# A change to a kernel

A Trainium2 kernel in Tile for eight cores. Each change is traced through the code before it is run; then its result is given, and at the end why.

## The inputs

From the reference program:

~~~python
kernel_name = 'mk_prb_d1_jaxref_r4_77c99b'
~~~

The reference program's inputs, by name, type and shape, before any split over the cores:

~~~text
L0_attn_x: bfloat16 [8, 512, 256]
L0_attn_Wqkv: bfloat16 [256, 768]
L0_attn_bqkv: bfloat16 [768]
L0_attn_Wout: bfloat16 [256, 256]
L0_attn_bout: bfloat16 [256]
L0_ffn_router_w: bfloat16 [256, 8]
L0_ffn_router_b: bfloat16 [8]
L0_ffn_w1: bfloat16 [8, 256, 1024]
L0_ffn_b1: bfloat16 [8, 1024]
L0_ffn_w2: bfloat16 [8, 1024, 256]
L0_ffn_b2: bfloat16 [8, 256]
~~~

## The kernel

This version passes the check below. Parts that the changes do not touch are left out, as marked.

~~~python
import numpy as np
import concourse.bass as bass
import concourse.tile as tile
from concourse import mybir
from concourse.libnrt import (
    PhysicalAddress,
    get_dma_mask_from_physical,
    logical_to_physical_core_id,
)
from concourse.kernels.custom_comms.operand import DstId, remote_transfer
F32 = mybir.dt.float32
BF = mybir.dt.bfloat16
U32 = mybir.dt.uint32
U16 = mybir.dt.uint16
I32 = mybir.dt.int32
F16 = mybir.dt.float16
AF = mybir.ActivationFunctionType
OP = mybir.AluOpType
AX = mybir.AxisListType
# ... lines 20 to 26 stand in the diff
def kernel(tc, ins, outs):
    nc = tc.nc
    x = ins["L0_attn_x"]
    wqkv, bqkv = ins["L0_attn_Wqkv"], ins["L0_attn_bqkv"]
    wout, bout = ins["L0_attn_Wout"], ins["L0_attn_bout"]
    rw, rb = ins["L0_ffn_router_w"], ins["L0_ffn_router_b"]
    w1, b1, w2, b2 = ins["L0_ffn_w1"], ins["L0_ffn_b1"], ins["L0_ffn_w2"], ins["L0_ffn_b2"]
# ... lines 34 to 43 left out
    early = [("ident", np.eye(128)), ("hm", hm), ("iota8", e8), ("e256", 256 * e8), ("c256", 1536 - 256 * e8)]
# ... lines 45 to 54 left out
    with tc.sbuf_pool(name="sb", bufs=1) as sb, tc.psum_pool(name="ps", bufs=1) as psp:
        tab = {}
        def table(name, arrays):
            t_ = sb.tile([128, sum(a.shape[1] for _, a in arrays)], F16, name=name)
            d_ = nc.inline_tensor(np.concatenate([a.astype(np.float16) for _, a in arrays], 1))
            nc.sync.dma_start(out=t_[:], in_=d_[:])
            o = 0
            for n_, a in arrays:
                tab[n_] = t_[:, o : o + a.shape[1]]
                o += a.shape[1]
        xt = sb.tile([128, 4, 256], BF, name="xt")
# ... lines 66 to 68 left out
        table("early", early)
        wq_s = sb.tile([128, 2, 768], BF, name="wq_s")
        nc.sync.dma_start(out=wq_s[:], in_=wqkv[:, :].rearrange("(k p) n -> p k n", p=128))
        rw_s = sb.tile([128, 2, 8], BF, name="rw_s")
        nc.sync.dma_start(out=rw_s[:], in_=rw[:, :].rearrange("(k p) n -> p k n", p=128))
        brow = sb.tile([70, 128], BF, name="brow")
        nc.sync.dma_start(out=brow[0:6, :], in_=bqkv[:].rearrange("(c p) -> c p", p=128))
        nc.sync.dma_start(out=brow[6:70, :], in_=b1[:, :].rearrange("e (c p) -> (e c) p", p=128))
        rbb_s = sb.tile([128, 8], BF, name="rbb_s")
        nc.sync.dma_start(out=rbb_s[:], in_=rb[:].unsqueeze(0).broadcast_to([128, 8]))
        table("late", late)
        w1t = sb.tile([128, NE, 2, 1024], BF, name="w1t")
        w2t = sb.tile([128, NE, 8, 256], BF, name="w2t")
        wo_s = sb.tile([128, 2, 256], BF, name="wo_s")
        b29 = sb.tile([9, 256], BF, name="b29")
        bo_s = sb.tile([1, 256], BF, name="bo_s")
        for e in range(NE):
            nc.sync.dma_start(out=w1t[:, e], in_=w1[e].rearrange("(k p) h -> p k h", p=128))
            nc.sync.dma_start(out=w2t[:, e], in_=w2[e].rearrange("(c p) d -> p c d", p=128))
            if e == 1:
# ... lines 89 to 94 stand in the diff
        for _ in range(11):
            nc.tensor.matmul(pw[:], wz[:, 0:128], wz[:], start=True, stop=True)
        xn = sb.tile([128, 4, 256], BF, name="xn")
        st = sb.tile([128, 4, 6], F32, name="st")
        mv = sb.tile([128, 4, 2], F32, name="mv")
        rstd = sb.tile([128, 4], F32, name="rstd")
        epst = sb.tile([128, 1], F32, name="epst")
        nc.vector.memset(epst[:], 1e-5)
        for t in range(4):
            nc.vector.bn_stats(st[:, t, :], xt[:, t, :])
            nc.vector.bn_aggr(mv[:, t, :], st[:, t, :])
            if t % 2:
                u = slice(t - 1, t + 1)
                nc.scalar.activation(rstd[:, u], mv[:, u, 1], AF.Ln, bias=epst[:])
                nc.scalar.activation(rstd[:, u], rstd[:, u], AF.Exp, scale=-0.5)
        for t in range(4):
            nc.vector.tensor_scalar(xn[:, t, :], xt[:, t, :], mv[:, t, 0:1], rstd[:, t : t + 1], OP.subtract, OP.mult)
        ones16 = sb.tile([128, 128], F16, name="ones16")
        nc.gpsimd.memset(ones16[:], 1.0)
        onb = sb.tile([128, 128], BF, name="onb")
# ... lines 115 to 117 left out
        Vbd = sb.tile([128, 8, 8, 32], BF, name="Vbd")
        nc.gpsimd.memset(Vbd[:], 0.0)
        identb = sb.tile([128, 128], BF, name="identb")
        nc.gpsimd.tensor_copy(identb[:], tab["ident"])
        hmf = sb.tile([128, 2], F32, name="hmf")
        nc.gpsimd.tensor_copy(hmf[:], tab["hm"])
        xnT = sb.tile([128, 2, 512], BF, name="xnT")
        for k in range(2):
            pt = psp.tile([128, 512], BF, name="pt", tag="a", bufs=2)
            for t in range(4):
                nc.tensor.transpose(pt[:, t * 128 : (t + 1) * 128], xn[:, t, k * 128 : (k + 1) * 128], identb[:])
            if k:
                nc.scalar.copy(xnT[:, k, :], pt[:])
            else:
                nc.vector.tensor_copy(xnT[:, k, :], pt[:])
        aT = sb.tile([128, 2, 512], BF, name="aT")
        qT = sb.tile([128, 2, 512], BF, name="qT")
        Kbd = sb.tile([128, 2, 8, 2, 64], BF, name="Kbd")
        chk = sb.tile([128, 2, 32], F32, name="chk")
        xg = sb.tile([128, NR * W + 4, 2], BF, name="xg")
        ys = []
        for g, (lo, hi) in enumerate(GROUPS):
            ys.append(sb.tile([128, 1 + (hi - lo) * W, 2], BF, name=f"yg{g}"))
            nc.gpsimd.memset(ys[g][:, 0:1, :], 0.0)
        att = sb.tile([128, 4, 256], F32, name="att")
        wo1 = sb.tile([128, 2, 1024], BF, name="wo1")
        wo2 = sb.tile([128, 8, 256], BF, name="wo2")
        pa_cm = tc.psum_pool(name="pa", bufs=1)
        pa = pa_cm.__enter__()
        at_cm = tc.sbuf_pool(name="at", bufs=1)
        at = at_cm.__enter__()
        P = at.tile([128, 2, 4, 8, 192], BF, name="P")
        xi = at.tile([128, 512, 2], BF, name="xi")
        for k in range(2):
            nc.gpsimd.tensor_copy(xi[:, :, k], xnT[:, k, :])
        mlr = sb.tile([128, 2, 64], BF, name="mlr")
        nc.gpsimd.tensor_copy(mlr[:].rearrange("p a b -> p (a b)"), tab["mlr"])
        on32 = sb.tile([128, 32], BF, name="on32")
        nc.gpsimd.tensor_copy(on32[:], tab["on32"])
        nc.gpsimd.memset(P[:, :, :, 0, 0:64], 0.0)
        nc.gpsimd.memset(P[:, :, :, 7, 128:192], 0.0)
        Gb = sb.tile([128, 4, 9], BF, name="Gb")
        nc.gpsimd.memset(Gb[:, :, 0:1], 1.0)
        qkp = {}
        def qk(m, which):
            dst = psp.tile([128, 512], F32, name="pq" if which else "pk", tag="a", bufs=2)
            qkp.setdefault(m, []).append(dst)
            o = 0 if which else 256
            for k in range(2):
                nc.tensor.matmul(
                    dst[:], wq_s[:, k, o + m * 128 : o + (m + 1) * 128], xnT[:, k, :], start=(k == 0), stop=(k == 1)
                )
        def k_out(m, e, eng):
            o_, i_ = Kbd[:, m, :, e, :], qkp[m][0][:].rearrange("p (b c) -> p b c", b=8)
            if eng is nc.scalar:
                nc.scalar.activation(o_, i_, AF.Identity, bias=kb2[:, m, e : e + 1], scale=hmf[:, e : e + 1])
            else:
                nc.vector.tensor_scalar(o_, i_, bcol[:, 2 + m : 3 + m], hmf[:, e : e + 1], OP.add, OP.mult)
        def q_out(m, eng):
            if eng is nc.scalar:
                nc.scalar.activation(qT[:, m, :], qkp[m][1][:], AF.Identity, bias=bcol[:, m : m + 1])
            else:
                nc.vector.tensor_scalar(qT[:, m, :], qkp[m][1][:], bcol[:, m : m + 1], None, OP.add)
        pvs = {}
        def vbd(hh):
            pvs[hh] = psp.tile([128, 4, 8, 16], F32, name="pv", tag="n", bufs=2)
# ... lines 184 to 195 left out
        def v_out(hh, e, copy):
            ps_ = slice(64 * e, 64 * e + 64)
            copy(Vbd[ps_, 4 * hh : 4 * hh + 4, :, 16 * e : 16 * e + 16], pvs[hh][ps_])
        def shaped(ap, sr):
            return ap if sr is None else ap.shape_from_register(sr)
        def win(kb):
            return (64 if kb == 0 else 0), (128 if kb == 7 else 192)
        def scores(m, kc, rr):
            l_ = 64 if kc == 0 else 0
            h_ = 320 if kc == 3 else 384
            s_ = pa.tile([128, 2, 512], F32, name="s_", tag="s", bufs=2)
            for j in range(2):
                kb = 2 * kc + j
                lo, hi = win(kb)
                q0 = 64 * kb - 64 + lo
                for r2 in range(2):
                    r = 2 * rr + r2
                    nc.tensor.matmul(
                        s_[:, r2, j * 192 + lo : j * 192 + hi],
                        Kbd[32 * r : 32 * r + 32, m, kb, :, :],
                        qT[32 * r : 32 * r + 32, m, q0 : q0 + hi - lo],
                        start=True,
                        stop=True,
                    )
            nc.scalar.activation(
                P[:, m, 2 * rr : 2 * rr + 2, 2 * kc : 2 * kc + 2, :].rearrange("p r b c -> p r (b c)")[:, :, l_:h_],
                s_[:, :, l_:h_],
                AF.Exp,
                scale=0.25,
            )
        def mask(m, kc, rr, eng=None):
            pm = P[:, m, 2 * rr : 2 * rr + 2, 2 * kc : 2 * kc + 2, :].rearrange("p r b (s c) -> p r b s c", c=64)[
                :, :, :, 0:3:2, :
            ]
            (eng or nc.vector).tensor_tensor(pm, pm, mlr[:].unsqueeze(1).unsqueeze(1).broadcast_to([128, 2, 2, 2, 64]), OP.mult)
        nd = {}
# ... lines 232 to 238 stand in the diff
                for r in range(4):
                    nc.tensor.matmul(
                        dst[32 * r : 32 * r + 32, q0 : q0 + hi - lo],
                        Vbd[:, kb, 4 * m + r, :] if dst is num else on32[:],
                        P[:, m, r, kb, lo:hi],
                        start=(kb == 0),
                        stop=(kb == 7),
                        skip_group_check=True,
                        tile_position=(0, 32 * r),
                    )
        def divide_log(m):
            nd[m] += [at.tile([128, 512], F32, name="lnd", bufs=2), at.tile([128, 512], F32, name="rec", bufs=2)]
            nc.scalar.activation(nd[m][2][:], nd[m][1][:], AF.Ln)
            nc.scalar.activation(nd[m][3][:], nd[m][2][:], AF.Exp, scale=-1.0)
            nc.sync.dma_start(
                out=chk[:, m, :], in_=nd[m][2][0:128:16, :].rearrange("r (a b) -> r a b", b=32)
            )
        def divide(m):
            nc.vector.tensor_tensor(aT[:, m, :], nd[m][0][:], nd[m][3][:], OP.mult)
        def out_proj(h, dst):
            for t in (2 * h, 2 * h + 1):
                ts_ = slice(t * 128, (t + 1) * 128)
                pd = dst[:, 256 * (t % 2) : 256 * (t % 2) + 256]
                nc.tensor.matmul(pd, GT[:, ts_], b29[:], start=(t % 2 == 0), stop=False, skip_group_check=True)
                for m in range(2):
                    nc.tensor.matmul(
                        pd, aT[:, m, ts_], wo_s[:, m, :], start=False, stop=(m == 1), skip_group_check=True
                    )
            nc.vector.tensor_tensor(
                att[:, 2 * h : 2 * h + 2, :],
                dst.rearrange("p (t d) -> p t d", t=2),
                xt[:, 2 * h : 2 * h + 2, :],
                OP.add,
            )
# ... lines 273 to 279 stand in the diff
                for k in range(2):
                    s_ = sra if k or key in ready else None
                    nc.tensor.matmul(
                        shaped(ph, s_ and s_[0]),
                        w1e(k, c),
                        shaped(xe_[:, :, k], s_ and s_[1]),
                        start=(k == 0),
# ... lines 287 to 300 stand in the diff
                    shaped(d["h"][:, c, :], n_),
# ... lines 302 to 326 stand in the diff
                x=xg[:, W * e : W * e + W, :],
                w1=lambda k, c: w1t[:, e, k, c * 128 : (c + 1) * 128],
                w2=lambda c, i: w2t[:, e, c, i * 128 : (i + 1) * 128],
                b=lambda c: bcol[:, 6 + 8 * e + c : 7 + 8 * e + c],
            )
        def further_weights(j):
            q_ = nc.gpsimd if j else nc.sync
            e_j = q_.value_load(ro[0:1, 3 + j : 4 + j], min_val=0, max_val=NE - 1)
            q_.dma_start(out=wo1[:], in_=w1[bass.ds(e_j, 1)].rearrange("e (k p) h -> p (e k) h", p=128))
# ... lines 336 to 344 stand in the diff
                b=lambda c: bj[:, j, c : c + 1],
            )
        def first(e, cs, tiles, act=(1, 3, 5, 7)):
# ... lines 348 to 362 stand in the diff
            gather(gth[g][:, h], ys[g][:], idx2[:, 64 * g + 32 * h : 64 * g + 32 * h + 33])
        def add(g, t, a_, o_):
            pt2 = psp.tile([128, 2, 256], F32, name="pt2", tag="n", bufs=2)
            for k in range(2):
                q0 = 256 * (t % 2) + 128 * k
                for i in range(2):
                    nc.tensor.matmul(
# ... lines 370 to 379 stand in the diff
                    for t in range(4):
                        b0, b1_ = max(0, 2 * t - 1), min(8, 2 * t + 3)
                        nk = b1_ - b0
                        L = 64 * nk
                        ts_ = slice(128 * t, 128 * t + 128)
                        sf = lt.tile([128, 2, 256], F32, name="sf", bufs=1)
                        for e in range(2):
                            nc.tensor.matmul(
                                phs[e][:, 0:L], qT[rs, m, ts_], Kbd[rs, m, b0:b1_, e, :], start=True, stop=True
                            )
                            nc.scalar.activation(sf[:, e, 0:L], phs[e][:, 0:L], AF.Copy, scale=0.25)
# ... lines 391 to 398 left out
                        nm = lt.tile([128, 2], F32, name="nm", bufs=1)
                        nc.vector.tensor_reduce(nm[:], sv, AX.X, OP.max)
                        nc.vector.tensor_scalar(nm[:], nm[:], -1.0, None, OP.mult)
                        for e in range(2):
                            nc.scalar.activation(sf[:, e, 0:L], sf[:, e, 0:L], AF.Exp, bias=nm[:, e : e + 1])
                        sm = lt.tile([128, 2], F32, name="sm", bufs=1)
                        nc.vector.tensor_reduce(sm[:], sv, AX.X, OP.add)
                        nc.vector.reciprocal(sm[:], sm[:])
                        pn = lt.tile([128, 4, 2, 64], F32, name="pn", bufs=1)
                        for e in range(2):
                            nc.vector.tensor_scalar(
# ... lines 410 to 413 left out
                                OP.mult,
                            )
                        pT = lt.tile([128, 4, 128], BF, name="pT", bufs=1)
                        for i in range(nk):
                            nc.tensor.transpose(
                                phs[2][:, 128 * i : 128 * i + 128], pn[:, i, :, :].rearrange("p e c -> p (e c)"), identf[:]
                            )
                        nc.scalar.copy(pT[:, 0:nk, :], phs[2][:, 0 : 128 * nk].rearrange("p (b c) -> p b c", c=128))
                        for i in range(nk):
                            nc.tensor.matmul(
                                phs[3][rs, 0:128],
                                Vbd[:, b0 + i, 4 * m + r, :],
                                pT[:, i, :],
                                start=(i == 0),
# ... lines 428 to 441 stand in the diff
        with tc.manual_schedule(engines={ET.PE, ET.Activation, ET.DVE, ET.Pool}):
            bcol = sb.tile([128, 70], F32, name="bcol")
            pb = psp.tile([128, 70], BF, name="pb", tag="a", bufs=2)
            nc.tensor.transpose(pb[:], brow[:], identb[0:70, 0:70])
            nc.scalar.copy(bcol[:], pb[:])
            kb2 = sb.tile([128, 2, 2], F32, name="kb2")
            nc.vector.tensor_tensor(
# ... lines 449 to 451 left out
                OP.mult,
            )
            hd = pa.tile([128, 2, 512], F32, name="hd", tag="s", bufs=2)
# ... lines 455 to 460 left out
            qk(0, 0)
            qk(0, 1)
            k_out(0, 0, nc.scalar)
# ... lines 464 to 467 left out
            nc.vector.tensor_tensor(lg[:], pl, rbb_s[:].unsqueeze(1).broadcast_to([128, 4, 8]), OP.add)
# ... lines 469 to 477 left out
            for k in range(2):
                nc.vector.tensor_tensor(
                    oh[:, :, k, :],
                    tab["iota8"].unsqueeze(1).broadcast_to([128, 4, 8]),
# ... lines 482 to 485 left out
            nc.vector.tensor_tensor(msk[:], oh[:, :, 0, :], oh[:, :, 1, :], OP.add)
            pp = hd[:, 1, 0:40].rearrange("p (t e) -> p t e", e=8)
            for t in range(5):
                for u in range(min(t, 3) + 1):
                    nc.tensor.matmul(
                        pp[:, t, :], tab["tri"] if u == t else ones16[:], msk[:, u, :], start=(u == 0), stop=(u == min(t, 3))
                    )
            for hh, e in ((0, 0), (0, 1), (1, 0)):
                v_out(hh, e, nc.scalar.copy)
            k_out(0, 1, nc.vector)
            dm = psp.tile([128, 512], F32, name="dm", tag="a", bufs=2)
            def warm(n):
                nc.tensor.matmul(dm[:, 0:n], wz[:, 0:128], wz[:, 0:n], start=True, stop=True)
            warm(512)
# ... lines 500 to 510 stand in the diff
            nc.vector.tensor_tensor(sl[:], pp[:, 0:4, :], tab["e256"].unsqueeze(1).broadcast_to([128, 4, 8]), OP.add)
            inc = sb.tile([128, 8], F32, name="inc")
            nc.vector.tensor_tensor_scan(inc[:], on8[:], fo[:], 0.0, OP.mult, OP.add)
            prod = sb.tile([128, 4, 2, 16], F32, name="prod")
            nc.vector.tensor_tensor(
                prod[:, :, :, 0:8], oh[:], sl[:].unsqueeze(2).broadcast_to([128, 4, 2, 8]), OP.mult
            )
            oo = sb.tile([128, 8], F32, name="oo")
            nc.vector.scalar_tensor_tensor(oo[:], inc[:], float(W), tab["c256"], OP.mult, OP.add)
            cnt = sb.tile([128, 8], F32, name="cnt")
            nc.vector.tensor_copy(cnt[:], pp[:, 4, :])
            s2 = sb.tile([128, 4, 8], F32, name="s2")
            nc.vector.scalar_tensor_tensor(
                s2[:], pp[:, 0:4, :], W - 0.5, oo[:].unsqueeze(1).broadcast_to([128, 4, 8]), OP.is_gt, OP.mult
            )
            nc.vector.tensor_tensor(
                prod[:, :, :, 8:16], oh[:], s2[:].unsqueeze(2).broadcast_to([128, 4, 2, 8]), OP.mult
            )
            slot = sb.tile([128, 8], I32, name="slot")
            with nc.allow_low_precision("whole numbers below 4096"):
                nc.vector.tensor_reduce(slot[:].rearrange("p (t k) -> p t k", k=2), prod[:], AX.X, OP.add)
            qi = sb.tile([128, 4, 8], I32, name="qi")
# ... lines 533 to 538 left out
            for i in range(2):
                nc.vector.tensor_scalar(B[:, i, :], tab["iota0"][:, 0 : 16 * NR], qf[:, 1, i : i + 1], None, OP.is_equal)
            digit(0, OP.bitwise_and, 15)
            A16 = sb.tile([128, 8, 16], F16, name="A16")
            nc.vector.tensor_tensor(
                A16[:],
                tab["iota0"][:, 0:16].unsqueeze(1).broadcast_to([128, 8, 16]),
                qf[:, 0, :].unsqueeze(2).broadcast_to([128, 8, 16]),
                OP.is_equal,
            )
            A2 = sb.tile([128, 8, 16], F16, name="A2")
            nc.vector.tensor_tensor(
                A2[:].rearrange("p (t k) c -> p t k c", k=2),
                A16[:].rearrange("p (t k) c -> p t k c", k=2),
# ... lines 553 to 588 stand in the diff
            gs = sb.tile([128, 4], F32, name="gs")
            G = sb.tile([128, 4, 8], F32, name="G")
            sel = sb.tile([128, 3, 8], F32, name="sel")
            sn = sb.tile([128, 2, 3, 8], F32, name="sn")
            snr = sb.tile([128, 2, 3], F32, name="snr")
            ro = sb.tile([128, 7], I32, name="ro")
            rs_ = sb.tile([128, 3], I32, name="rs_")
            nvf = sb.tile([128, 3], F32, name="nvf")
            more = sb.tile([128, 1], F32, name="more")
            bj = sb.tile([128, 3, 8], F32, name="bj")
# ... lines 599 to 609 stand in the diff
            rel = sb.tile([128, 3, 8], F16, name="rel")
            sls = sb.tile([128, 24, 8], F16, name="sls")
            idx2 = sb.tile([128, 193], U16, name="idx2")
            nc.gpsimd.memset(idx2[:, 192:193], 0)
            def x_idx0():
                nc.vector.tensor_copy(slf[:], slot[:])
                nc.vector.tensor_scalar(ing[:, 0], slf[:], GROUPS[0][1] * W - 0.5, None, OP.is_lt)
                nc.vector.tensor_scalar(ing[:, 2], slf[:], GROUPS[2][0] * W - 0.5, None, OP.is_gt)
            def x_idx1():
                nc.vector.tensor_tensor(ing[:, 1], ing[:, 0], ing[:, 2], OP.is_equal)
                for g, (lo, _) in enumerate(GROUPS):
                    nc.vector.scalar_tensor_tensor(rel[:, g], slf[:], 1.0 - lo * W, ing[:, g], OP.add, OP.mult)
            def x_idx2():
                nc.vector.tensor_tensor(
                    sls[:],
                    rel[:].rearrange("p g i -> p (g i)").unsqueeze(2).broadcast_to([128, 24, 8]),
                    tab["div16"].unsqueeze(1).broadcast_to([128, 24, 8]),
                    OP.mult,
                )
            def x_idx3():
                pq2 = psp.tile([128, 512], F32, name="pq2", tag="n", bufs=2)[:, 0:192]
                nc.tensor.matmul(pq2, tab["sel16"], sls[:].rearrange("p a b -> p (a b)"), start=True, stop=True)
# ... lines 632 to 650 stand in the diff
                    bcol[:, 6:70].rearrange("p (e c) -> p c e", c=8).unsqueeze(1).broadcast_to([128, 3, 8, 8]),
# ... lines 652 to 659 stand in the diff
            def x_pbo():
                pbo = psp.tile([128, 512], F32, name="pbo", tag="n", bufs=2)[0:1, 0:256]
                for k in range(2):
                    nc.tensor.matmul(pbo, bvb[:, k : k + 1], wo_s[:, k, :], start=(k == 0), stop=(k == 1))
                nc.vector.tensor_tensor(b29[0:1, :], pbo, bo_s[:], OP.add)
            def x_pg():
                pg = psp.tile([128, 512], F32, name="pg", tag="n", bufs=2)[0:9, :]
# ... lines 667 to 706 stand in the diff
                out_proj(h, po[:])
            for e in range(1, NE + 2):
                for q in range(4):
                    if e <= NE:
# ... lines 711 to 752 stand in the diff
            for h in range(2):
                pick(2, h)
            for t in range(4):
# ... lines 756 to 763 stand in the diff
        gather_to_rank0(tc, out, every, mine)
        lt_cm.__exit__(None, None, None)
        pf_cm.__exit__(None, None, None)
def gather_to_rank0(tc, out, every, mine):
    nc = tc.nc
    ov = out[:, :, :].rearrange("r (t p) d -> p t r d", p=128)
    with tc.collective(replica_groups=[list(range(8))], shared_outs=[every[:]], sems=4) as cc:
        for arm in tc.SwitchCoreId([ET.Pool, ET.SP], n=512):
# ... lines 772 to 774 left out
            mask = get_dma_mask_from_physical(arm.pa.phys, dst)
            if rank != 0:
                for t in range(4):
                    cc.remote_dma_fused(
                        [
                            remote_transfer(
                                dst_ids=[DstId(rid=pa.rid, pnc=pa.pnc)],
                                dma_engine_mask=mask,
                                remote_sem=cc.sems[t].sem,
                                src=mine[:, t, :],
# ... lines 785 to 788 left out
            else:
                cc.wait_entry_barrier(synchronizes=[every[:]])
                total = 0
                for r in range(1, 8):
                    src = logical_to_physical_core_id((arm.logical + r) % 128, arm.node_id_4, trn_type="TRN2")
                    total += bin(get_dma_mask_from_physical(src, dst)).count("1")
# ... lines 795 to 798 left out
~~~

## The check

Each version is built for the chip and then run in the instruction-level simulator with its race detector on. The run must end, and the outputs must be finite and agree with the reference within bounds. A version can fail by a data race, a semaphore race, a deadlock, NaN or inf, wrong values, a read of memory that it has not written, or a refusal by the build. The simulator fills memory that was never written with NaN and refuses most reads of bytes that still belong to an earlier tile. Tile gives a tile its slot at its first write; tiles of one tag take their slots in the order in which the code first writes them, while other ready work may be reordered; a deadlock over slots is found when the kernel is built.

## Change 1, to the kernel above

~~~diff
--- before.py
+++ after.py
@@ -20,7 +20,7 @@
 ET = mybir.EngineType
 NE = 8
 W = 256
-GROUPS = ((0, 7), (7, 9), (9, 11))
+GROUPS = ((0, 6), (6, 9), (9, 11))
 NR = 12
 def input_shard_spec():
     return {"L0_attn_x": (("core_a", "core_b", "hbm"), None, None)}
@@ -89,6 +89,10 @@
                 nc.sync.dma_start(out=wo_s[:], in_=wout[:, :].rearrange("(k p) n -> p k n", p=128))
                 nc.sync.dma_start(out=b29[1:9, :], in_=b2[:, :])
                 nc.sync.dma_start(out=bo_s[:], in_=bout[:].unsqueeze(0))
+        steps_ = {
+            eng: {1: q_.to_reg(1), 2: q_.to_reg(2) if eng is ET.PE else None}
+            for eng, q_ in ((ET.PE, nc.tensor), (ET.Activation, nc.scalar), (ET.DVE, nc.vector))
+        }
         wz = sb.tile([128, 512], BF, name="wz")
         nc.vector.memset(wz[:], 0.0)
         pw = psp.tile([128, 512], F32, name="pw", tag="a", bufs=2)
@@ -232,7 +236,7 @@
         def values(m, kb):
             lo, hi = win(kb)
             q0 = 64 * kb - 64 + lo
-            if kb == 0:
+            if m and kb == 0:
                 nd[m] = [psp.tile([128, 512], F32, name=n_, tag="n", bufs=2) for n_ in ("num", "den")]
             num, den = nd[m]
             for dst in (num, den):
@@ -273,7 +277,7 @@
         def gather(dst, src, ix_):
             nc.gpsimd.indirect_copy(dst.bitcast(U32), src.bitcast(U32), ix_, i_know_this_is_slow=True)
         ready = set()
-        def up(cs, hT, tiles, xe_, w1e, bias, sra, act=(1, 2, 4, 5, 7)):
+        def up(cs, hT, tiles, xe_, w1e, bias, sra, act, d):
             for c in cs:
                 key, b_ = tiles(c)
                 ph = b_[:, 0:W]
@@ -287,14 +291,17 @@
                         stop=(k == 1),
                     )
                 ready.add(key)
+                eng = ET.Activation if c in act else ET.DVE
+                sr = d.get(eng, (None,))[0]
+                o_, i_ = shaped(hT[:, c, :], sr), shaped(ph, sr)
                 if c in act:
-                    nc.scalar.activation(hT[:, c, :], ph, AF.Relu, bias=bias(c))
+                    nc.scalar.activation(o_, i_, AF.Relu, bias=bias(c))
                 else:
-                    nc.vector.tensor_scalar(hT[:, c, :], ph, bias(c), 0.0, OP.add, OP.max)
+                    nc.vector.tensor_scalar(o_, i_, bias(c), 0.0, OP.add, OP.max)
         def down(e, i, py):
             d = st_[e]
             for c in range(8):
-                n_ = d["n"][0] if ("y", e % 2, i) in ready or c else None
+                n_ = d[ET.PE][0]
                 nc.tensor.matmul(
                     shaped(py[:, i, :], n_),
                     d["w2"](c, i),
@@ -302,25 +309,32 @@
                     start=(c == 0),
                     stop=(c == 7),
                 )
-            ready.add(("y", e % 2, i))
-        def loads(t_, n, lo, hi):
+        ENG = {ET.PE: nc.tensor, ET.Activation: nc.scalar, ET.DVE: nc.vector}
+        def loads(t_, n, lo, hi, eng=ET.PE):
             _, v = nc.values_load_multi_w_load_instructions(
                 t_[0:1, 0:n],
-                engines=(ET.PE,),
+                engines=(eng,),
                 min_val=lo,
                 max_val=hi,
                 skip_runtime_bounds_check_because="clamped on the vector engine",
             )
             return v
-        def shapes(first, dims):
-            regs = [nc.tensor.shape_register(first + i) for i in range(len(dims))]
-            nc.tensor.move_shape(regs, [[d] for d in dims])
+        def shapes(eng, first, dims):
+            one = steps_[eng][1]
+            regs = [ENG[eng].shape_register(first + i) for i in range(len(dims))]
+            for i in range(0, len(dims), 4):
+                ENG[eng].move_shape(
+                    regs[i : i + 4], [[(steps_[eng][d], n_)] + [(one, one)] * 3 for d, n_ in dims[i : i + 4]]
+                )
             return regs
-        def sizes():
-            v = loads(ri, 8, 1, 256)
-            r = [r for e in range(0, NE, 2) for r in shapes(2 * e, [(1, v[e]), (2, v[e]), (1, v[e + 1]), (2, v[e + 1])])]
-            for e in range(NE):
-                st_[e] = dict(n=(r[2 * e], r[2 * e + 1]))
+        def sizes(eng, es=range(NE)):
+            src, o = (ri, 0) if es[0] < NE else (rs_, NE)
+            src = src[:, es[0] - o : es[-1] + 1 - o]
+            v = loads(src, len(es), 1, 256, eng)
+            dims = (1, 2) if eng is ET.PE else (1,)
+            r = shapes(eng, len(dims) * min(es[0], 8), [(d, v_) for v_ in v for d in dims])
+            for i, e in enumerate(es):
+                st_.setdefault(e, {})[eng] = r[len(dims) * i : len(dims) * (i + 1)]
         st_ = {}
         def expert(e):
             st_[e].update(
@@ -336,9 +350,9 @@
             q_.dma_start(out=wo2[:], in_=w2[bass.ds(e_j, 1)].rearrange("e (c p) d -> p (e c) d", p=128))
         def further(j):
             e = NE + j
-            v = loads(rs_[:, j : j + 1], 1, 1, 256)
-            st_[e] = dict(
-                n=shapes(16, [(1, v[0]), (2, v[0])]),
+            for eng in (ET.PE,) if j else (ET.PE, ET.Activation, ET.DVE):
+                sizes(eng, range(e, e + 1))
+            st_[e].update(
                 x=xg[:, W * e : W * e + W, :],
                 w1=lambda k, c: wo1[:, k, c * 128 : (c + 1) * 128],
                 w2=lambda c, i: wo2[:, c, i * 128 : (i + 1) * 128],
@@ -348,15 +362,15 @@
             d = st_[e]
             if cs[0] == 0:
                 d["h"] = sb.tile([128, 8, W], BF, name="hT", bufs=3)
-            up(cs, d["h"], tiles, d["x"], d["w1"], d["b"], d["n"], act)
-        def y_out(e, py, eng):
+            up(cs, d["h"], tiles, d["x"], d["w1"], d["b"], d[ET.PE], act, d)
+        def y_out(e, py, eng, h=slice(0, 2)):
             g = [lo <= e < hi for lo, hi in GROUPS].index(True)
             o = 1 + W * (e - GROUPS[g][0])
-            o_ = ys[g][:, o : o + W, :].rearrange("p s i -> p i s")
+            o_, py = ys[g][:, o : o + W, :].rearrange("p s i -> p i s")[:, h], py[:, h]
             if eng is nc.scalar:
-                nc.scalar.copy(o_, py[:])
+                nc.scalar.copy(o_, py)
             else:
-                nc.vector.tensor_copy(o_, py[:])
+                nc.vector.tensor_copy(o_, py)
         gth = [sb.tile([128, 2, 516, 2], BF, name=f"gth{g}") for g in range(3)]
         acc = sb.tile([128, 4, 256], F32, name="acc")
         def pick(g, h):
@@ -370,10 +384,13 @@
                         pt2[:, k, 128 * i : 128 * i + 128], gth[g][:, t // 2, q0 : q0 + 128, i], identb[:], start=True, stop=True
                     )
             nc.vector.scalar_tensor_tensor(acc[:, t, :], pt2[:, 0, :], g1[:, t, 0:1], a_[:, t, :], OP.mult, OP.add)
-            nc.vector.scalar_tensor_tensor(o_[:, t, :], pt2[:, 1, :], g1[:, t, 1:2], acc[:, t, :], OP.mult, OP.add)
+            tmp = sb.tile([128, 256], F32, name="tmp", bufs=4)
+            nc.scalar.activation(tmp[:], pt2[:, 1, :], AF.Copy, scale=g1[:, t, 1:2])
+            q_ = nc.vector if g else nc.gpsimd
+            q_.tensor_tensor(o_[:, t, :], acc[:, t, :], tmp[:], OP.add)
         def safe_attention():
             identf = lt.tile([128, 128], F32, name="identf", bufs=1)
-            nc.vector.tensor_copy(identf[:], tab["ident"])
+            nc.gpsimd.tensor_copy(identf[:], tab["ident"])
             for m in range(2):
                 for r in range(4):
                     rs = slice(32 * r, 32 * r + 32)
@@ -428,14 +445,15 @@
                                 stop=(i == nk - 1),
                                 tile_position=(0, 32 * r),
                             )
-                        nc.vector.tensor_copy(aT[rs, m, ts_], phs[3][rs, 0:128])
-        def check():
+                        nc.scalar.copy(aT[rs, m, ts_], phs[3][rs, 0:128])
+        ok1 = sb.tile([128, 1], BF, name="ok1")
+        def check0():
             ok = sb.tile([128, 64], F32, name="ok")
-            ok1 = sb.tile([128, 1], BF, name="ok1")
             ckf = chk[:].rearrange("p m b -> p (m b)")
             nc.vector.tensor_scalar(ok[:], ckf, -41.0, None, OP.is_ge)
             nc.vector.scalar_tensor_tensor(ok[:], ckf, 41.0, ok[:], OP.is_le, OP.mult)
             nc.vector.tensor_reduce(ok1[:], ok[:], AX.X, OP.min)
+        def check1():
             pok = psp.tile([128, 512], F32, name="pok", tag="n", bufs=2)[:, 0:1]
             nc.tensor.matmul(pok, onb[:], ok1[:], start=True, stop=True)
             nc.vector.scalar_tensor_tensor(ro[:, 6:7], pok, 127.5, more[:], OP.is_lt, OP.add)
@@ -500,11 +518,9 @@
             steps = [(m, kc, rr) for m in range(2) for kc in range(4) for rr in range(2)]
             for i in range(4):
                 scores(*steps[i])
-                mask(*steps[i], nc.gpsimd)
-                if i < 2:
-                    warm(384)
-                else:
-                    qk(1, i - 2)
+                if i < 3:
+                    mask(*steps[i], nc.gpsimd)
+                warm(384 if i < 2 else 512)
             fo = sb.tile([128, 8], F32, name="fo")
             nc.vector.tensor_scalar(fo[:], pp[:, 4, :], W + 0.5, None, OP.is_gt)
             sl = sb.tile([128, 4, 8], F32, name="sl")
@@ -553,36 +569,38 @@
                 tab["tok"].unsqueeze(2).unsqueeze(3).broadcast_to([128, 4, 2, 16]),
                 OP.mult,
             )
-            for e in range(2):
-                k_out(1, e, nc.vector)
+            ri = sb.tile([128, 8], I32, name="ri")
+            nc.vector.tensor_scalar(ri[:], cnt[:], 1.0, float(W), OP.max, OP.min)
             for i in range(2, 8):
                 nc.vector.tensor_scalar(B[:, i, :], tab["iota0"][:, 0 : 16 * NR], qf[:, 1, i : i + 1], None, OP.is_equal)
             pij = psp.tile([128, 512], F32, name="pij", tag="n", bufs=2)
             pi, pj = pij[0:16, 0 : 16 * NR], pij[:, 256 : 256 + 16 * NR]
+            warm(512)
             for i in range(8):
                 nc.tensor.matmul(pi, A2[:, i, :], B[:, i, :], start=(i == 0), stop=(i == 7))
                 if i == 1:
                     scores(*steps[4])
                 if i == 5:
                     scores(*steps[5])
-            v_out(1, 1, nc.vector.tensor_copy)
             ix = sb.tile([16, 16 * NR], F16, name="ix")
             nc.vector.tensor_copy(ix[:], pi)
-            mask(*steps[4])
-            scores(*steps[6])
+            qk(1, 0)
             nc.tensor.matmul(pj, tab["rep16"][0:16, :], ix[:], start=True, stop=True)
             idx = sb.tile([128, 16 * NR + 1], U16, name="idx")
             nc.gpsimd.memset(idx[:, 16 * NR :], 0)
             nc.vector.tensor_copy(idx[:, 0 : 16 * NR], pj)
             for c in range(NR // 2):
                 gather(xg[:, 2 * W * c : 2 * W * c + 516, :], xi[:], idx[:, 32 * c : 32 * c + 33])
-            ri = sb.tile([128, 8], I32, name="ri")
-            nc.vector.tensor_scalar(ri[:], cnt[:], 1.0, float(W), OP.max, OP.min)
+            scores(*steps[6])
+            qk(1, 1)
+            k_out(1, 0, nc.vector)
             scores(*steps[7])
             q_out(1, nc.scalar)
-            sizes()
-            for i in (5, 6, 7):
+            k_out(1, 1, nc.scalar)
+            v_out(1, 1, nc.vector.tensor_copy)
+            for i in (3, 4, 5):
                 mask(*steps[i])
+            sizes(ET.PE)
             gd = sb.tile([128, 4], F32, name="gd")
             gt = sb.tile([128, 4], F32, name="gt")
             g1 = sb.tile([128, 4, 2], F32, name="g1")
@@ -599,11 +617,15 @@
             be = sb.tile([128, 3, 8, 8], F32, name="be")
             bvb = sb.tile([128, 2], BF, name="bvb")
             GT = sb.tile([9, 512], BF, name="GT")
-            def x_gates():
+            def x_gate0():
                 nc.vector.tensor_tensor(gd[:], mx[:, :, 1], mx[:, :, 0], OP.subtract)
+            def x_gate1():
                 nc.scalar.activation(gt[:], gd[:], AF.Exp)
+            def x_gate2():
                 nc.vector.tensor_scalar(gs[:], gt[:], 1.0, None, OP.add)
+            def x_gate3():
                 nc.vector.reciprocal(g1[:, :, 0], gs[:])
+            def x_gate4():
                 nc.vector.tensor_tensor(g1[:, :, 1], gt[:], g1[:, :, 0], OP.mult)
             slf = sb.tile([128, 8], F32, name="slf")
             ing = sb.tile([128, 3, 8], F32, name="ing")
@@ -632,19 +654,22 @@
                 nc.vector.tensor_copy(idx2[:, 0:192], pq2)
             def x_exp0():
                 nc.vector.tensor_tensor(oh[:], oh[:], g1[:].unsqueeze(3).broadcast_to([128, 4, 2, 8]), OP.mult)
+            def x_exp1():
                 nc.vector.tensor_tensor(G[:], oh[:, :, 0, :], oh[:, :, 1, :], OP.add)
+            def x_exp2():
                 for j in range(3):
                     nc.vector.scalar_tensor_tensor(sel[:, j, :], inc[:], float(j + 1), fo[:], OP.is_equal, OP.mult)
-            def x_exp1():
+                nc.vector.tensor_scalar(more[:], inc[:, 7:8], 1.5, None, OP.is_gt)
+            def x_exp3():
                 nc.vector.tensor_tensor(sn[:, 0], sel[:], cnt[:].unsqueeze(1).broadcast_to([128, 3, 8]), OP.mult)
                 nc.vector.tensor_tensor(sn[:, 1], sel[:], tab["iota8"].unsqueeze(1).broadcast_to([128, 3, 8]), OP.mult)
+            def x_exp4():
                 nc.vector.tensor_reduce(snr[:], sn[:], AX.X, OP.add)
-            def x_exp2():
+            def x_exp5():
                 nc.vector.tensor_scalar(nvf[:], snr[:, 0, :], -float(W), 1.0, OP.add, OP.max)
+                nc.vector.tensor_copy(ro[:, 3:6], snr[:, 1, :])
+            def x_exp6():
                 nc.vector.tensor_copy(rs_[:], nvf[:])
-                nc.vector.tensor_copy(ro[:, 3:6], snr[:, 1, :])
-            def x_exp3():
-                nc.vector.tensor_scalar(more[:], inc[:, 7:8], 1.5, None, OP.is_gt)
             def x_bj():
                 nc.vector.tensor_tensor(
                     be[:],
@@ -652,8 +677,9 @@
                     sel[:].unsqueeze(2).broadcast_to([128, 3, 8, 8]),
                     OP.mult,
                 )
+                further_weights(0)
+            def x_bj2():
                 nc.vector.tensor_reduce(bj[:], be[:], AX.X, OP.add)
-                further_weights(0)
             def x_gb():
                 nc.vector.tensor_copy(Gb[:, :, 1:9], G[:])
                 nc.vector.tensor_copy(bvb[:], bcol[:, 4:6])
@@ -667,40 +693,55 @@
                 for t in range(4):
                     nc.tensor.matmul(pg[:, t * 128 : (t + 1) * 128], Gb[:, t, :], identb[:], start=True, stop=True)
                 nc.scalar.copy(GT[:], pg)
+            vals = [(m, kb) for m in range(2) for kb in range(8)]
+            def some_values(n):
+                for _ in range(n):
+                    values(*vals.pop(0))
+            nd[0] = [psp.tile([128, 512], F32, name=n_, tag="n", bufs=2) for n_ in ("num", "den")]
+            for _ in range(3):
+                nc.tensor.matmul(nd[0][0][:], wz[:, 0:128], wz[:], start=True, stop=True)
+            some_values(3)
+            expert(0)
             pys = [psp.tile([128, 2, 256], F32, name=f"py{i}", tag="a", bufs=2) for i in range(2)]
-            vals = [(m, kb) for m in range(2) for kb in range(8)]
-            expert(0)
+            def early(c):
+                first(0, range(c, c + 1), lambda c: (("a", c % 4), pys[c % 2][:, c % 4 // 2, :]), ())
             for i in range(8, len(steps)):
+                scores(*steps[i])
+                mask(*steps[i - 2], nc.gpsimd if i in (12, 14) else None)
+                if i < 11:
+                    some_values((2, 2, 1)[i - 8])
                 if i == 8:
-                    values(*vals.pop(0))
-                    values(*vals.pop(0))
-                scores(*steps[i])
-                if i > 8:
-                    mask(*steps[i - 1])
-                if i <= 10:
-                    values(*vals.pop(0))
-                    values(*vals.pop(0))
-                else:
-                    first(0, range(i - 11, i - 10), lambda c: (("a", c % 2), pys[c % 2][:].rearrange("p i d -> p (i d)")), ())
+                    sizes(ET.DVE)
                 if i == 11:
                     divide_log(0)
-                if i == 14:
+                if i == 12:
                     divide(0)
-            mask(*steps[-1])
+                if i >= 9:
+                    early(i - 9)
+                if i >= 13:
+                    some_values(2)
+            for i in (14, 15):
+                mask(*steps[i])
+            sizes(ET.Activation)
             pa_cm.__exit__(None, None, None)
             pf_cm = tc.psum_pool(name="pf", bufs=1, reuse_waits="tile")
             pf = pf_cm.__enter__()
             phs = [pf.tile([128, 512], F32, name=f"ph{i}") for i in range(4)]
             tiles = lambda c: (c % 4, phs[c % 4])
-            units = [lambda c=c: first(0, range(c, c + 1), tiles) for c in range(5, 8)]
-            extra = [x_gates, x_exp0, x_exp1, x_idx0, x_exp2, x_exp3, x_bj, x_idx1, x_gb, x_idx2, x_pbo, x_idx3, x_pg]
+            units = [lambda c=c: first(0, range(c, c + 1), tiles) for c in range(7, 8)]
+            extra = [
+                x_exp2, x_gate0, x_exp3, x_gate1, x_exp4, x_idx0, x_exp5, x_gate2, x_exp6, x_bj, x_gate3, x_bj2, x_gate4,
+                x_idx1, x_exp0, x_idx2, x_exp1, x_idx3, x_gb, x_pbo, x_pg,
+            ]
             def w_(e, q):
                 if q == 0:
                     expert(e) if e < NE else further(0)
-                first(e, range(2 * q, 2 * q + 2), tiles)
+                first(e, range(2 * q, 2 * q + 2), tiles, (1, 3, 5, 7) if e % 2 else (1, 2, 4, 5, 7))
             def y_(e, i):
                 down(e, i, pys[e % 2])
-                if i:
+                if e == NE:
+                    y_out(e, pys[e % 2], nc.vector if i else nc.scalar, slice(i, i + 1))
+                elif i:
                     y_out(e, pys[e % 2], nc.scalar if e % 2 else nc.vector)
             def project(h):
                 po = psp.tile([128, 512], F32, name="po", tag="n", bufs=2)
@@ -711,42 +752,41 @@
                         units.append(lambda e=e, q=q: w_(e, q))
                     if q % 2:
                         units.append(lambda e=e, q=q: y_(e - 1, q // 2))
-                    if e >= 2 and extra:
-                        units.append(extra.pop(0))
+                    for _ in range(1 + q % 2):
+                        if e >= 2 and extra:
+                            units.append(extra.pop(0))
+                    if 31 <= 4 * e + q < 35:
+                        units.append(lambda t=4 * e + q - 31: add(0, t, att, acc))
+                    if e == 5 and q in (0, 2):
+                        units.append(check1 if q else check0)
                 if e in (5, 6):
                     units.append(lambda e=e: project(e - 5))
-                if e == 7:
-                    units.append(check)
-                    units.append(lambda: pick(0, 0))
-                    units.append(lambda: pick(0, 1))
-                if e == 8:
-                    units.append(lambda: add(0, 0, att, acc))
-                    units.append(lambda: add(0, 1, att, acc))
-                if e == 9:
-                    units.append(lambda: add(0, 2, att, acc))
-                    units.append(lambda: add(0, 3, att, acc))
+                if e == 6:
+                    for h in range(2):
+                        units.append(lambda h=h: pick(0, h))
+            for h in range(2):
+                units.append(lambda h=h: pick(1, h))
             for u in units:
                 u()
                 if vals:
                     for _ in range(2):
                         values(*vals.pop(0))
-                    if not vals:
-                        divide_log(1)
-                        divide(1)
-                        at_cm.__exit__(None, None, None)
+                    after = [lambda: divide_log(1), lambda: divide(1), lambda: at_cm.__exit__(None, None, None)]
+                elif after:
+                    after.pop(0)()
         lt_cm = tc.sbuf_pool(name="lt", bufs=1, reuse_waits="tile")
         lt = lt_cm.__enter__()
         rare = nc.values_load(
-            ro[0:1, 6:7], engines=(ET.PE, ET.Activation, ET.DVE, ET.Pool), min_val=0, max_val=2
+            ro[0:1, 6:7], engines=(ET.PE, ET.Activation, ET.DVE, ET.Pool, ET.SP), min_val=0, max_val=2
         )
-        with tc.If(rare > 0, preferred_fallthrough_block=False):
+        with tc.If(rare > 0, preferred_fallthrough_block=False), tc.For_i(0, rare, 1):
             safe_attention()
             for h in range(2):
                 out_proj(h, phs[h][:])
             for j in (1, 2):
                 further_weights(j)
                 further(j)
-                first(NE + j, range(8), tiles)
+                first(NE + j, range(8), tiles, range(8))
                 for i in range(2):
                     down(NE + j, i, pys[j % 2])
                 y_out(NE + j, pys[j % 2], nc.scalar)
@@ -756,8 +796,6 @@
                 add(0, t, att, acc)
                 add(2, t, acc, acc)
         mine = lt.tile([128, 4, 256], BF, name="mine", bufs=1)
-        for h in range(2):
-            pick(1, h)
         for t in range(4):
             add(1, t, acc, mine)
         every = lt.tile([128, 4, 8, 256], BF, name="every", bufs=1)
~~~

### Trace

1. Diff by hunk.
 - `GROUPS` becomes (0,6),(6,9),(9,11): sizes of `ys`, ranges of `ing`/`rel`.
 - `steps_`: constant registers on PE, Activation, DVE.
 - `values`: `nd[0]` is allocated outside it.
 - `up`: shaped reads of `ph` and writes of `hT`. `down`: every matmul shaped.
 - `loads`/`shapes`/`sizes`: per engine. `further`, `first`: changed calls inside; `y_out`: a new argument.
 - `add`: new `tmp` (bufs=4), ACT scaling, Pool add. `safe_attention`: copies move to Pool/ACT. `check` splits.
 - Score phase: masks, `qk(1,*)`, `k_out(1,*)`, `v_out(1,1)` and `ri` move.
 - `x_*` helpers split. Loop over steps 8..15 rewritten, `early` writes `pys`. Unit list reordered.
 - Tail: `For_i(0, rare, 1)` inside the `If`, SP gets `rare`; `pick(1)` moves earlier.

2. Groups. `ys` widths are 1+1536, 1+768, 1+512 slots; the sum is unchanged. An overflow place p≥256 with `inc`=1 gives p+1536+256, so p=256 maps to 2048 = 8*256, inside group 1 (1536..2303). `ing[:,1]` is 1 where `ing0` equals `ing2`, both zero there. `rel` in group 0 reaches 1536, exact in fp16. Experts 6, 7, 8 fill group 1, and 0 to 5 fill group 0.

3. Is every mask applied before its values? Masks 0,1,2 run on Pool, 3,4,5 on DVE, then `mask(*steps[i - 2]...)` gives 6..13, then 14,15. Before the loop `some_values(3)` takes kb 0..2, steps 0..3. At i=8: kb 3,4 need steps up to 5. At i=9: kb 5,6 need 6 and 7, masked at i=8 and i=9. At i=10: kb 7. 3+2+2+1=8. At i=13 (1,0),(1,1) need 8,9; at i=14 10,11; at i=15 12,13, masked at 14 and, just before, at 15. (1,6),(1,7) run after the first unit, after masks 14 and 15.

4. Does `after` exist when needed? `vals` holds two entries at the first unit, so the list is bound there; units 2, 3, 4 run `divide_log(1)`, `divide(1)` and the `at` exit. `P`, `lnd` and `rec` have no later user in the code.

5. Slots of tag "n": pv, pv, `pij`, num0, den0, num1, den1, then `pq2` and others. num0 and den0 need the `idx` copy and `v_out(1,1)`, both written before them. num1 and den1 at i=13 need `divide_log(0)` at i=11 and `divide(0)` at i=12. `pq2` comes at e=4, long after `divide(1)`. No backward wait.

6. Tag "a", from `qk(0, 0)` on: pk0, pq0, `dm`, pk1, pq1, `pys0`, `pys1`. The last `warm(512)` precedes `qk(1, 0)`, so `dm` is free for pq1. `pys0` and `pys1` need both `k_out(1,*)` and `q_out(1)`; all precede `early(0)` at i=9. `early(0)` writes `pys[0]` first and `early(1)` `pys[1]`, the allocation order.

7. Warm-up matmuls into `nd[0][0]`: start=True zeros over a whole bank, then `values(0,0)` with start=True per 32-partition quadrant. The Trainium skill, on PSUM, says such a matmul clears the bits over the bank in the quadrants it writes, so kb=1's columns 128..191 are overwritten, not added to stale data.

8. Are `pys` columns beyond n read unwritten? `down` is now shaped even at c=0, while `y_out` reads 256 columns. `early` uses keys ("a", 0..3) on `pys[c % 2][:, c % 4 // 2, :]`: c=0 half 0 of pys0, c=1 half 0 of pys1, c=2 half 1 of pys0, c=3 half 1 of pys1. Each first k=0 matmul has `s_` None and writes all 256 columns. The tiles are never reallocated, so the excess is finite and initialised.

9. Is `hT` read beyond n? `up` writes n columns, and `down` reads `shaped(d["h"][:, c, :], n_)` with the same count. Early c=0..6 use DVE, whose sizes load at i=8; c=7 uses ACT, loaded before the units. Experts 9,10 lack ACT sizes, but `range(8)` sends everything to ACT with sr None, reading the full first 256 columns of `phs`. Those were written in full at the first use of keys 0..3 (c=7 of expert 0, then expert 1).

10. Two groups in one `pys` bank: each `up` pair and each `down` chain of eight is consecutive on PE, so a start in one half clears bits only of finished groups. DVE reads against PE writes in one bank are ordered by the scheduler's bank tracking.

11. Shape registers: PE 2*e up to 15, then 16,17; ACT and DVE 0..7, then 8. `steps_[eng][2]` is None off PE, but dims there are only (1,). Batches of four divide 16 and 8 evenly. The form with three (one, one) pairs is not contradicted by any printed line.

12. Order of helpers. Six pops per e from e=2: indices 0..5, 6..11, 12..17, then 18..20 at e=5, q=0 and 1. `x_exp5` (6) writes `ro[:, 3:6]` before `x_bj` (9) loads it. `x_exp6` (8) writes `rs_` and `x_bj2` (11) `bj` before `further(0)` at e=8. `x_gate4` (12) precedes `x_exp0` (14), `x_exp1` (16), `x_gb` (18), `x_pg` (20); project(0) follows at the end of e=5. `more` is written in `x_exp2`, before `check1`.

13. Picks and adds. `y_(5,1)` is at e=6, q=3, and `pick(0,*)` follows; `add(0,t)` runs at 4e+q=31..34, after both projects. `pick(1,*)` follows `y_(8,1)` at e=9, q=3. For e=8 ACT reads half 0 and DVE half 1, in one bank that the scheduler serialises.

14. `add`: `pt2` is read by DVE and ACT in one bank, again tracked. Pool touches only `acc` and `tmp` in SBUF, so the skill's ban on GpSimd in PSUM is respected. `AF.Copy` with a [128,1] scale: the skill's ACTIVATE takes a per-partition pointer scale. `tmp` costs 4 KiB per partition.

15. `rare` may be 2, so the body may run twice. Is it idempotent? `safe_attention` rebuilds `aT` from q, K, V; `out_proj` rewrites `att`; `add(0, t, att, acc)` resets `acc` before `add(2, t, acc, acc)`. A second trip gives the same values. `rare` now reaches SP as well, which the loop needs; the back edge is a full barrier. Group 1 depends on `xn` only, so the early pick stays valid.

16. Weighing. No ordering cycle, unwritten read or wrong index was found. The riskiest new access is the full read of `pys` in `y_out` after wholly shaped `down` matmuls; the unshaped first matmul under keys ("a", 0..3) closes it. The residue is builder behaviour around shape registers on ACT/DVE and the dynamic loop. The forecast is a pass.

Verdict before the run: it passes the check (chance of passing: 75 in 100).

### Result

The version passed the check.

## Why change 1 passed

A near version read memory that it had not written, or went out of bounds:

~~~text
concourse.bass_interp.WorkerFailure: Worker process crashed during simulation: 1 (exit code 1), 2 (exit code 1), 3 (exit code 1), 4 (exit code 1), 5 (exit code 1), 6 (exit code 1), 7 (exit code 1), 8 (exit code 1)
Worker 1 raised RuntimeError: Attempt to read data for sbuf tensor hT_637 (id: 98) accessed memory that's partially uninitialized
(The other workers' errors are in this exception's `raised`, and on stderr.)
~~~

From that version to this one (the hunks that bear on the fault; 10 others are left out):

~~~diff
--- before.py
+++ after.py
@@ -302,5 +302,5 @@
             d = st_[e]
             for c in range(8):
-                n_ = d[ET.PE][0] if ("y", e % 2, i) in ready or c else None
+                n_ = d[ET.PE][0]
                 nc.tensor.matmul(
                     shaped(py[:, i, :], n_),
@@ -310,5 +310,4 @@
                     stop=(c == 7),
                 )
-            ready.add(("y", e % 2, i))
         ENG = {ET.PE: nc.tensor, ET.Activation: nc.scalar, ET.DVE: nc.vector}
         def loads(t_, n, lo, hi, eng=ET.PE):
@@ -698,21 +698,25 @@
                 for _ in range(n):
                     values(*vals.pop(0))
+            nd[0] = [psp.tile([128, 512], F32, name=n_, tag="n", bufs=2) for n_ in ("num", "den")]
+            for _ in range(3):
+                nc.tensor.matmul(nd[0][0][:], wz[:, 0:128], wz[:], start=True, stop=True)
             some_values(3)
             expert(0)
             pys = [psp.tile([128, 2, 256], F32, name=f"py{i}", tag="a", bufs=2) for i in range(2)]
             def early(c):
-                first(0, range(c, c + 1), lambda c: (("a", c % 2), pys[c % 2][:].rearrange("p i d -> p (i d)")), ())
+                first(0, range(c, c + 1), lambda c: (("a", c % 4), pys[c % 2][:, c % 4 // 2, :]), ())
             for i in range(8, len(steps)):
                 scores(*steps[i])
-                mask(*steps[i - 2])
+                mask(*steps[i - 2], nc.gpsimd if i in (12, 14) else None)
                 if i < 11:
                     some_values((2, 2, 1)[i - 8])
+                if i == 8:
+                    sizes(ET.DVE)
                 if i == 11:
                     divide_log(0)
-                    sizes(ET.DVE)
                 if i == 12:
                     divide(0)
-                if i >= 11:
-                    early(i - 11)
+                if i >= 9:
+                    early(i - 9)
                 if i >= 13:
                     some_values(2)
~~~

The easiest place to break was the first `down` on each half of `pys`. `y_out` copies all 256 columns, so every column must have been written before. The earlier kernel got this from an unshaped c=0 matmul. That was safe because `up` then wrote all 256 columns of `hT[:, c, :]`.

This change shapes `up`'s output (`o_, i_ = shaped(hT[:, c, :], sr), shaped(ph, sr)`), so only n columns of `hT` exist. The near version still had `if ("y", e % 2, i) in ready or c else None`. Its None also removed the shape from the moving operand, `shaped(d["h"][:, c, :], n_)`, so a 256-column read met unwritten bytes. The message names `hT_637`, "partially uninitialized". It names no instruction, but `down` is the only reader of `hT`, and of its reads only these first c=0 ones lacked the runtime count.

Here `n_ = d[ET.PE][0]` keeps every read of `hT` to what was written. The full write of `pys` moves to `early`, whose `pys[c % 2][:, c % 4 // 2, :]` has four keys and covers both halves of both tiles. The near version's `early` wrote only the first half, because `ph = b_[:, 0:W]`. The rule, that `down`'s matmuls may not read never-written bytes of `hT`, comes from the message and the check.

On a chip. No chip run of this version is shown, and a pass in the simulator leaves that open.

The trace in hindsight. The forecast was right. Steps 8 and 9 decided it: `down` reads `hT` with the count that `up` wrote, and the unshaped first matmuls under keys ("a", 0..3) fill all four `pys` halves. Recounted, c=0..3 give pys0 half 0, pys1 half 0, pys0 half 1, pys1 half 1. The schedule counts also hold: 3+2+2+1=8 values, six pops per e, 4e+q from 31 to 34, slot 2048 in group 1.

Step 11 rested on the builder accepting the (one, one) pairs, and the pass settles that doubt. Step 5 listed tag "n" with some lines left out. Whether the run entered the `rare` body is not shown, so a second trip of step 15 stays open.

To carry over. When a producer's writes are cut to a runtime size, check every consumer that still reads the full width on its first use, and find which other instruction now fills the columns that this full-width access used to initialise.
